# A change to a kernel

A Trainium2 kernel in Tile for eight cores. Each change is traced through the code before it is run; then its result is given, and at the end why.

## The inputs

From the reference program:

~~~python
kernel_name = 'mk_decoder_postln_d1_seqx_r4_0f1b91'
~~~

The reference program's inputs, by name, type and shape, before any split over the cores:

~~~text
x: bfloat16 [16, 256, 512]
ctx_2048: bfloat16 [16, 256, 512]
L0_attn_Wq: bfloat16 [512, 2048]
L0_attn_bq: bfloat16 [2048]
L0_attn_Wk: bfloat16 [512, 512]
L0_attn_bk: bfloat16 [512]
L0_attn_Wv: bfloat16 [512, 512]
L0_attn_bv: bfloat16 [512]
L0_attn_Wo: bfloat16 [2048, 512]
L0_attn_bo: bfloat16 [512]
L0_xattn_w: bfloat16 [512]
L0_xattn_u: bfloat16 [512]
L0_ffn_W: bfloat16 [512, 512]
L0_ffn_bias: bfloat16 [512]
L0_ffn_rw1: bfloat16 [64, 512]
L0_ffn_rb1: bfloat16 [64]
L0_ffn_rw2: bfloat16 [32, 64]
L0_ffn_rb2: bfloat16 [32]
L0_ffn_A: bfloat16 [16, 16, 512]
L0_ffn_B: bfloat16 [16, 512, 16]
L0_ffn_gates: bfloat16 [16]
~~~

## The kernel

This version passes the check below.

~~~python
import numpy as np
import ml_dtypes
import concourse.bass as bass
from concourse import mybir
from concourse.kernels.custom_comms.mesh import tile_mesh_allgather_device
BF = mybir.dt.bfloat16
F = mybir.dt.float32
U32 = mybir.dt.uint32
A = mybir.ActivationFunctionType
OP = mybir.AluOpType
RG = [list(range(8))]
SH = ("core_a", "core_b", "hbm")
H, HKV, D, G = 16, 4, 128, 4
SCALE = 0.25
EPS = 1e-5
SAFE = 2.0 ** 60
def input_shard_spec():
    return {"x": (SH, None, None), "ctx_2048": (SH, None, None)}
def _consts():
    d = np.arange(128)
    eye = np.eye(128)
    theta = 1.0 / 10000.0 ** (np.arange(0, 128, 2, dtype=np.float64) / 128)
    ang = np.arange(256)[None, :] * np.repeat(theta, 2)[:, None]
    sgn = np.where(d % 2 == 0, -1.0, 1.0)[:, None]
    e0 = np.zeros((128, 128))
    e0[0, :] = 1.0
    iota = np.broadcast_to(np.repeat(np.arange(16), 16)[None, :], (128, 256))
    return np.concatenate([eye, e0, np.cos(ang), sgn * np.sin(ang), iota],
                          axis=1).astype(ml_dtypes.bfloat16)
def kernel(tc, ins, outs):
    nc = tc.nc
    V, S, T, P, SY = nc.vector, nc.scalar, nc.tensor, nc.gpsimd, nc.sync
    with tc.sbuf_pool(name="cst", bufs=1) as cs, tc.sbuf_pool(name="wk", bufs=2) as wk, \
            tc.sbuf_pool(name="act", bufs=3) as ac, \
            tc.psum_pool(name="mm", bufs=3) as pm, tc.psum_pool(name="po", bufs=2) as po, \
            tc.psum_pool(name="tp", bufs=2) as tpp, tc.psum_pool(name="ch", bufs=1) as pch:
        S.preload_act_table_set("natural_log_exp_and_others")
        warm = cs.tile([128, 512], BF, name="warm")
        V.memset(warm[:], 0.0)
        csa = cs.tile([128, 256], BF, name="csa")
        csb = cs.tile([128, 768], BF, name="csb")
        tabs = nc.inline_tensor(_consts(), name="tables")
        SY.dma_start(out=csa[:], in_=tabs[:, 0:256])
        xT = cs.tile([128, 4, 512], BF, name="xT")
        wk_s = cs.tile([128, 4, 512], BF, tag="sA", name="wk_s")
        wk_d = ins["L0_attn_Wk"][:].rearrange("(n p) c -> p n c", p=128)
        SY.dma_start(out=wk_s[:, :, 0:256], in_=wk_d[:, :, 0:256])
        SY.dma_start_transpose(out=xT[:, :, 0:256], in_=ins["x"][0])
        SY.dma_start(out=wk_s[:, :, 256:512], in_=wk_d[:, :, 256:512])
        SY.dma_start_transpose(out=xT[:, :, 256:512], in_=ins["x"][1])
        vec = cs.tile([32, 128], BF, name="vec")
        P.memset(vec[:], 0.0)
        P.dma_start(out=vec[16:20, :], in_=ins["L0_attn_bk"][:].rearrange("(h d) -> h d", d=128))
        P.dma_start(out=vec[0:16, :], in_=ins["L0_attn_bq"][:].rearrange("(h d) -> h d", d=128))
        P.dma_start(out=vec[20:24, :], in_=ins["L0_xattn_w"][:].rearrange("(h d) -> h d", d=128))
        P.dma_start(out=vec[24:28, :], in_=ins["L0_xattn_u"][:].rearrange("(h d) -> h d", d=128))
        P.dma_start(out=vec[28:29, 0:64], in_=ins["L0_ffn_rb1"][:].unsqueeze(0))
        wv_s = cs.tile([128, 4, 512], BF, tag="sB", name="wv_s")
        SY.dma_start(out=wv_s[:], in_=ins["L0_attn_Wv"][:].rearrange("(n p) c -> p n c", p=128))
        SY.dma_start(out=csb[:], in_=tabs[:, 256:1024])
        bvr = cs.tile([128, 512], BF, name="bvr")
        P.dma_start(out=bvr[:], in_=ins["L0_attn_bv"][:].unsqueeze(0).to_broadcast([128, 512]))
        bor = cs.tile([128, 512], BF, name="bor")
        P.dma_start(out=bor[:], in_=ins["L0_attn_bo"][:].unsqueeze(0).to_broadcast([128, 512]))
        rowb = cs.tile([128, 512], BF, name="rowb")
        V.memset(rowb[:], 0.0)
        P.dma_start(out=rowb[0:1, :], in_=ins["L0_ffn_bias"][:].unsqueeze(0))
        rw2 = cs.tile([32, 64], BF, name="rw2")
        P.dma_start(out=rw2[:], in_=ins["L0_ffn_rw2"][:])
        rg = cs.tile([128, 2, 16], BF, name="rg")
        P.dma_start(out=rg[64:65, 0, :], in_=ins["L0_ffn_rb2"][0:16].unsqueeze(0))
        P.dma_start(out=rg[64:65, 1, :], in_=ins["L0_ffn_gates"][:].unsqueeze(0))
        wq_s = cs.tile([128, 4, 4, 512], BF, tag="bA", name="wq_s")
        for g in range(4):
            SY.dma_start(out=wq_s[:, g], in_=ins["L0_attn_Wq"][:, g * 512:(g + 1) * 512].rearrange("(n p) c -> p n c", p=128))
        wo_s = cs.tile([128, 16, 512], BF, tag="bB", name="wo_s")
        xn = cs.tile([128, 4, 512], BF, name="xn")
        vT = cs.tile([128, 4, 512], BF, name="vT")
        wT = cs.tile([128, 4, 512], BF, name="wT")
        aT = cs.tile([128, 4, 256], BF, name="aT")
        r1T = cs.tile([128, 4, 64], BF, name="r1T")
        bsb = cs.tile([128, 16, 4, 16], BF, name="bsb")
        def wo_load(q):
            SY.dma_start(out=wo_s[:, q * 4:(q + 1) * 4, :], in_=ins["L0_attn_Wo"][q * 512:(q + 1) * 512, :].rearrange("(n p) c -> p n c", p=128))
        def late_loads(k):
            if k == -1:
                SY.dma_start(out=xn[:], in_=ins["x"][:].flatten_outer_dims().rearrange("(n p) c -> p n c", p=128))
            elif k in (2, 3):
                wo_load(k * 2 - 4)
                wo_load(k * 2 - 3)
            elif k == 4:
                SY.dma_start_transpose(out=vT[:], in_=ins["ctx_2048"][:].flatten_outer_dims())
            elif k == 5:
                SY.dma_start_transpose(out=wT[:], in_=ins["L0_ffn_W"][:])
            elif k == 6:
                SY.dma_start_transpose(out=r1T[:], in_=ins["L0_ffn_rw1"][:])
                SY.dma_start_transpose(out=aT[:], in_=ins["L0_ffn_A"][:].flatten_outer_dims())
            elif k == 7:
                SY.dma_start(out=bsb[:], in_=ins["L0_ffn_B"][:].rearrange("e (p j) r -> p e j r", j=4))
        def ix(t, i):
            if isinstance(i, int):
                return t[:, i]
            v = t[:, bass.ds(i, 1)]
            names = " ".join("abcd"[:len(v.shape) - 2])
            return v.rearrange(f"p o {names} -> p (o {names.split()[0]}) {' '.join(names.split()[1:])}")
        eye, e0 = (csa[:, i * 128:(i + 1) * 128] for i in range(2))
        cosb, sgnb = (csb[:, 256 * i:256 * (i + 1)] for i in range(2))
        iota = csb[:, 512:768]
        def rep(tab, n):
            return tab.unsqueeze(1).to_broadcast([128, n, 256])
        def mm(shape=(128, 512), dt=F):
            return pm.tile(list(shape), dt, tag="mm", name="mm")
        def ch(shape=(128, 512), dt=F):
            return pch.tile(list(shape), dt, tag="ch", name="ch")
        wp = mm()
        for i in range(10):
            T.matmul(wp[:], lhsT=warm[:, 0:128], rhs=warm[:], start=(i == 0), stop=(i == 9))
        epst = cs.tile([128, 1], F, name="epst")
        V.memset(epst[:], EPS)
        vp = tpp.tile([128, 32], BF, tag="tp", name="vp")
        T.transpose(vp[:], vec[:], eye[0:32, 0:32])
        vc = cs.tile([128, 32], F, name="vc")
        V.tensor_copy(out=vc[:], in_=vp[:])
        cn = cs.tile([128, 4], F, name="cn")
        V.tensor_tensor(out=cn[:], in0=vc[:, 20:24], in1=vc[:, 24:28], op=OP.add)
        V.tensor_scalar(out=cn[:], in0=cn[:], scalar1=-1.0, scalar2=None, op0=OP.mult)
        kr = cs.tile([128, 4, 512], BF, name="kr")
        def swapped(dst, src):
            SY.dma_start(out=dst[0:128:2], in_=src[1:128:2])
            return SY.dma_start(out=dst[1:128:2], in_=src[0:128:2]).ins
        def rope(out, src, sw):
            V.tensor_tensor(out=out, in0=src[:], in1=rep(cosb, 4), op=OP.mult)
            V.tensor_tensor(out=sw[:], in0=sw[:], in1=rep(sgnb, 4), op=OP.mult)
            return V.tensor_tensor(out=out, in0=out, in1=sw[:], op=OP.add).ins
        def proj(b, lhs, bias):
            qb = ac.tile([128, 4, 256], BF, tag="qb", name="qb")
            qw = ac.tile([128, 4, 256], BF, tag="qw", name="qw")
            for jp in range(2):
                p = mm((128, 2, 256))
                for jj in range(2):
                    j = jp * 2 + jj
                    for c in range(4):
                        T.matmul(p[:, jj, :], lhsT=lhs(c, j), rhs=xT[:, c, b * 256:(b + 1) * 256], start=(c == 0), stop=(c == 3))
                    S.activation(out=qb[:, j, :], in_=p[:, jj, :], func=A.Identity, bias=vc[:, bias + j:bias + j + 1])
            return qb, qw, swapped(qw, qb)
        def kproj(b):
            kb, kw, last = proj(b, lambda c, j: wk_s[:, c, j * 128:(j + 1) * 128], 16)
            rope(kr[:, :, b * 256:(b + 1) * 256], kb, kw)
            return last
        va = cs.tile([128, 4, 4, 130], BF, name="va")
        P.memset(va[:, :, :, 128:130], 1.0)
        def vproj(tt):
            p = mm()
            for c in range(4):
                T.matmul(p[:], lhsT=xT[:, c, tt * 128:(tt + 1) * 128], rhs=wv_s[:, c, :], start=(c == 0), stop=(c == 3))
            V.tensor_tensor(out=va[:, tt, :, 0:128], in0=p[:].rearrange("p (j d) -> p j d", j=4),
                            in1=bvr[:].rearrange("p (j d) -> p j d", j=4), op=OP.add)
        bp = cs.tile([128, 2, 128, 4], BF, name="bp")
        r2 = cs.tile([128, 16], BF, name="r2")
        hs = [cs.tile([128, 128], BF, name=f"hs{k}") for k in range(2)]
        def prep_ffn():
            for hf in range(2):
                tp = tpp.tile([128, 4, 128], BF, tag="tp", name="tpB")
                for o4 in range(4):
                    src = wk.tile([128, 128], BF, tag="bsrc", name="bsrc")
                    P.tensor_copy(out=src[:].rearrange("p (e r) -> p e r", r=16), in_=bsb[:, hf * 8:(hf + 1) * 8, o4, :])
                    T.transpose(tp[:, o4, :], src[:], eye)
                S.activation(out=bp[:, hf].rearrange("p a j -> p j a"), in_=tp[:], func=A.Copy)
            tp = tpp.tile([64, 32], BF, tag="tp", name="tpR")
            T.transpose(tp[:], rw2[:], eye[0:32, 0:32])
            P.memset(r2[64:128, :], 0.0)
            V.tensor_copy(out=r2[0:64, :], in_=tp[:, 0:16])
            V.tensor_tensor(out=r2[64:65, :], in0=rg[64:65, 0, :], in1=rg[64:65, 1, :], op=OP.add)
            for k in range(2):
                P.memset(hs[k][64:128, :], 0.0)
                P.memset(hs[k][64:65, :], 1.0)
        qr = cs.tile([128, 8, 4, 256], BF, name="qr")
        mark = {}
        def qproj(b, g):
            qb, qw, last = proj(b, lambda c, j: wq_s[:, g, c, j * 128:(j + 1) * 128], g * 4)
            with tc.issue_after(last):
                late_loads(b * 4 + g)
            mark[b, g] = rope(qr[:, b * 4 + g], qb, qw)
        on = cs.tile([128, 4, 16, 128], BF, name="on")
        rl = cs.tile([128, 2, 4, 2, 4], F, name="rl")
        oTs = {}
        def attn(b, g):
            P0 = ac.tile([128, 4, 256], BF, tag="P0", name="P0", bufs=2)
            P1 = ac.tile([128, 4, 128], BF, tag="P1", name="P1", bufs=2)
            q = qr[:, b * 4 + g]
            s0 = b * 256
            for jp in range(2):
                p = mm((128, 2, 256))
                for jj in range(2):
                    T.matmul(p[:, jj], lhsT=kr[:, jp * 2 + jj, s0:s0 + 128], rhs=q[:, jp * 2 + jj, :], start=True, stop=True)
                S.activation(out=P0[:, jp * 2:jp * 2 + 2, :], in_=p[:], func=A.Exp, scale=SCALE)
            P.affine_select(out=P0[:, :, 0:128], in_=P0[:, :, 0:128], pattern=[[0, 4], [1, 128]], compare_op=OP.is_ge, fill=0.0, base=0, channel_multiplier=-1)
            p = mm((128, 4, 128))
            for j in range(4):
                T.matmul(p[:, j], lhsT=kr[:, j, s0 + 128:s0 + 256], rhs=q[:, j, 128:256], start=True, stop=True)
            S.activation(out=P1[:], in_=p[:], func=A.Exp, scale=SCALE)
            P.affine_select(out=P1[:], in_=P1[:], pattern=[[0, 4], [1, 128]], compare_op=OP.is_ge, fill=0.0, base=0, channel_multiplier=-1)
            for th in range(2):
                if g == 0:
                    oTs[b * 2 + th] = ac.tile([128, 16, 128], BF, tag="oT", name="oT")
                for jp in range(2):
                    o = po.tile([128, 2, 256], F, tag="o", name="o")
                    for jj in range(2):
                        j = jp * 2 + jj
                        T.matmul(o[:, jj, 0:129], lhsT=P0[:, j, th * 128:(th + 1) * 128], rhs=va[:, b * 2, j, 0:129], start=True, stop=(th == 0))
                        if th == 1:
                            T.matmul(o[:, jj, 0:129], lhsT=P1[:, j, :], rhs=va[:, b * 2 + 1, j, 0:129], start=False, stop=True)
                    r = rl[:, b, g, th, jp * 2:jp * 2 + 2]
                    V.reciprocal(r, o[:, :, 128])
                    V.tensor_tensor(out=on[:, b * 2 + th, g * 4 + jp * 2:g * 4 + jp * 2 + 2, :], in0=o[:, :, 0:128],
                                    in1=r.unsqueeze(2).to_broadcast([128, 2, 128]), op=OP.mult)
                SY.dma_start_transpose(out=oTs[b * 2 + th][:, g * 4:g * 4 + 4, :],
                                       in_=on[:, b * 2 + th, g * 4:g * 4 + 4, :].rearrange("p h d -> p (h d)"))
        def slow_attn(b, g):
            q = ix(qr, b * 4 + g)
            for th in range(2):
                ns = th + 1
                ss = ac.tile([128, 4, 256], F, tag="ss", name="ss", bufs=1)
                for st in range(ns):
                    p = ch((128, 4, 128))
                    for j in range(4):
                        T.matmul(p[:, j], lhsT=q[:, j, th * 128:(th + 1) * 128], rhs=kr[:, j, bass.ds(b * 256 + st * 128, 128)],
                                 start=True, stop=True)
                    S.activation(out=ss[:, :, st * 128:(st + 1) * 128], in_=p[:], func=A.Copy, scale=SCALE)
                diag = ss[:, :, th * 128:(th + 1) * 128]
                P.affine_select(out=diag, in_=diag, pattern=[[0, 4], [-1, 128]], compare_op=OP.is_ge, fill=-1e30, base=0, channel_multiplier=1)
                mx = ac.tile([128, 4], F, tag="mx", name="mx", bufs=1)
                V.tensor_reduce(out=mx[:], in_=ss[:, :, 0:ns * 128], axis=mybir.AxisListType.X, op=OP.max)
                V.tensor_tensor(out=ss[:, :, 0:ns * 128], in0=ss[:, :, 0:ns * 128],
                                in1=mx[:].unsqueeze(2).to_broadcast([128, 4, ns * 128]), op=OP.subtract)
                pn = ac.tile([128, 4, 256], BF, tag="P0", name="pn", bufs=2)
                S.activation(out=pn[:, :, 0:ns * 128], in_=ss[:, :, 0:ns * 128], func=A.Exp)
                pt = ac.tile([128, 2, 4, 128], BF, tag="qb", name="pt")
                for st in range(ns):
                    tp = tpp.tile([128, 4, 128], BF, tag="tp", name="tps")
                    for j in range(4):
                        T.transpose(tp[:, j, :], pn[:, j, st * 128:(st + 1) * 128], eye)
                    V.tensor_copy(out=pt[:, st], in_=tp[:])
                for jp in range(2):
                    o = po.tile([128, 2, 256], F, tag="o", name="os")
                    for jj in range(2):
                        j = jp * 2 + jj
                        for st in range(ns):
                            T.matmul(o[:, jj, 0:129], lhsT=pt[:, st, j, :], rhs=ix(va, b * 2 + st)[:, j, 0:129],
                                     start=(st == 0), stop=(st == ns - 1))
                    r = ac.tile([128, 2], F, tag="rs", name="rs", bufs=1)
                    V.reciprocal(r[:], o[:, :, 128])
                    V.tensor_tensor(out=on[:, bass.ds(b * 2 + th, 1), bass.ds(g * 4 + jp * 2, 2), :].rearrange("p o j d -> p (o j) d"),
                                    in0=o[:, :, 0:128], in1=r[:].unsqueeze(2).to_broadcast([128, 2, 128]), op=OP.mult)
        def softmax_flag():
            flat = rl[:].rearrange("p a b c d -> p (a b c d)")
            ex = wk.tile([128, 2], F, tag="ex", name="ex")
            V.tensor_reduce(out=ex[:, 0:1], in_=flat, axis=mybir.AxisListType.X, op=OP.max)
            V.tensor_reduce(out=ex[:, 1:2], in_=flat, axis=mybir.AxisListType.X, op=OP.min)
            bad = wk.tile([128, 2], BF, tag="bad", name="bad")
            V.tensor_scalar(out=bad[:, 0:1], in0=ex[:, 0:1], scalar1=SAFE, scalar2=None, op0=OP.is_gt)
            V.tensor_scalar(out=bad[:, 1:2], in0=ex[:, 1:2], scalar1=1.0 / SAFE, scalar2=None, op0=OP.is_lt)
            bads = wk.tile([128, 8, 2], BF, tag="bads", name="bads")
            tile_mesh_allgather_device(tc, bads[:], bad[:], "R p f -> S p R f", replica_groups=RG)
            return bads
        def flag_value(bads):
            pf = ch((1, 16))
            T.matmul(pf[:], lhsT=va[:, 0, 0, 128:129], rhs=bads[:].rearrange("p r f -> p (r f)"), start=True, stop=True)
            fl = wk.tile([1, 1], F, tag="fl", name="fl")
            V.tensor_reduce(out=fl[:], in_=pf[:], axis=mybir.AxisListType.X, op=OP.add)
            fi = wk.tile([1, 1], mybir.dt.int32, tag="flag", name="flag")
            V.tensor_copy(out=fi[:], in_=fl[:])
            return nc.values_load(fi[0:1, 0:1], min_val=0, max_val=2048)
        def ln(ps, out, fast=False):
            st = wk.tile([128, 6], F, tag="st", name="st")
            mv = wk.tile([128, 2], F, tag="mv", name="mv")
            V.bn_stats(out=st[:], in_=ps)
            V.bn_aggr(out=mv[:], in_=st[:])
            lv = wk.tile([128, 1], F, tag="lv", name="lv")
            S.activation(out=lv[:], in_=mv[:, 1:2], func=A.Ln, bias=epst[:])
            rs = wk.tile([128, 1], F, tag="rs", name="rs")
            S.activation(out=rs[:], in_=lv[:], func=A.Exp, scale=-0.5)
            if fast:
                V.tensor_scalar(out=out, in0=ps, scalar1=mv[:, 0:1], scalar2=rs[:], op0=OP.subtract, op1=OP.mult)
            else:
                nm = wk.tile([128, 1], F, tag="nm", name="nm")
                V.scalar_tensor_tensor(out=nm[:], in0=mv[:, 0:1], scalar=-1.0, in1=rs[:], op0=OP.mult, op1=OP.mult)
                S.activation(out=out, in_=ps, func=A.Identity, scale=rs[:], bias=nm[:])
        x1a = cs.tile([128, 4, 512], BF, tag="sA", name="x1a")
        x1Ta = cs.tile([128, 4, 4, 128], BF, name="x1Ta")
        def attn_mm(tt, wo=None):
            fast = wo is None
            wo = wo_s if fast else wo
            p = mm()
            T.matmul(p[:], lhsT=eye, rhs=ix(xn, tt), start=True, stop=False)
            if fast:
                oT = oTs[tt]
            else:
                oT = ac.tile([128, 16, 128], BF, tag="oT", name="oTs")
                for q in range(2):
                    tp = tpp.tile([128, 8, 128], BF, tag="tp", name="tpo")
                    for i in range(8):
                        T.transpose(tp[:, i, :], ix(on, tt)[:, q * 8 + i, :], eye)
                    S.activation(out=oT[:, q * 8:q * 8 + 8, :], in_=tp[:], func=A.Copy)
            for h in range(16):
                T.matmul(p[:], lhsT=oT[:, h, :], rhs=wo[:, h, :], start=False, stop=(h == 15))
            return p
        def attn_ln(tt, p):
            x1 = ix(x1a, tt)
            ln(p[:], x1, fast=isinstance(tt, int) and tt == 3)
            tp = tpp.tile([128, 4, 128], BF, tag="tp", name="tpx")
            for c in range(4):
                T.transpose(tp[:, c, :], x1[:, c * 128:(c + 1) * 128], eye)
            if isinstance(tt, int) and tt < 2:
                S.activation(out=ix(x1Ta, tt), in_=tp[:], func=A.Copy)
            else:
                V.tensor_copy(out=ix(x1Ta, tt), in_=tp[:])
        def attn_out(tt):
            attn_ln(tt, attn_mm(tt))
        prev = {}
        x2a = cs.tile([128, 4, 512], BF, tag="sB", name="x2a")
        x2 = [x2a[:, tt, :] for tt in range(4)]
        x2T = [cs.tile([128, 4, 128], BF, name=f"x2T_{tt}") for tt in range(4)]
        def wkv(tt):
            b, th = tt // 2, tt % 2
            o_ = wk.tile([128, 4, 129], F, tag="ob", name="ob")
            p_ = wk.tile([128, 4, 129], BF, tag="pb", name="pb")
            q_ = wk.tile([128, 4, 129], BF, tag="qbs", name="qbs")
            a2 = wk.tile([128, 4, 129], F, tag="a2", name="a2")
            e2 = wk.tile([128, 4, 129], BF, tag="e2", name="e2")
            ev = wk.tile([128, 4, 129], BF, tag="ev", name="ev")
            P.memset(a2[:, :, 0:1], 0.0)
            for t_, init, pv in zip((o_, ev, e2), (-1e38, 0.0, 0.0), prev.get(b, (None,) * 3)):
                if th == 0:
                    P.memset(t_[:, :, 0:1], init)
                else:
                    P.tensor_copy(out=t_[:, :, 0:1], in_=pv[:, :, 128:129])
            prev[b] = (o_, p_, q_)
            k = x1Ta[:, tt]
            v = vT[:, :, tt * 128:(tt + 1) * 128]
            dl = wk.tile([128, 4, 128], F, tag="dl", name="dl")
            gg = wk.tile([128, 4, 128], F, tag="gg", name="gg")
            ff = wk.tile([128, 4, 128], BF, tag="ff", name="ff")
            t1 = wk.tile([128, 4, 128], BF, tag="t1", name="t1")
            t2 = wk.tile([128, 4, 128], BF, tag="t2", name="t2")
            lt = wk.tile([128, 4, 128], F, tag="lt", name="lt")
            rc = wk.tile([128, 4, 128], BF, tag="rc", name="rc")
            y = wk.tile([128, 4, 128], BF, tag="y", name="y")
            nh = 2
            VP = P if tt < 2 else V
            w_ = 4 // nh
            for hh in range(nh):
                cc = slice(hh * w_, (hh + 1) * w_)
                for c in range(hh * w_, (hh + 1) * w_):
                    V.tensor_tensor_scan(out=o_[:, c, 1:129], data0=k[:, c, :], data1=vc[:, 20 + c:21 + c].to_broadcast([128, 128]),
                                         initial=o_[:, c, 0:1], op0=OP.max, op1=OP.add)
                VP.tensor_tensor(out=dl[:, cc], in0=k[:, cc], in1=o_[:, cc, 0:128], op=OP.subtract)
                S.activation(out=a2[:, cc, 1:129], in_=dl[:, cc], func=A.Exp, scale=-1.0)
                VP.tensor_scalar(out=gg[:, cc], in0=dl[:, cc], scalar1=0.0, scalar2=None, op0=OP.min)
                S.activation(out=e2[:, cc, 1:129], in_=gg[:, cc], func=A.Exp)
                for c in range(hh * w_, (hh + 1) * w_):
                    S.activation(out=ff[:, c, :], in_=dl[:, c, :], func=A.Exp, scale=-1.0, bias=cn[:, c:c + 1])
            for hh in range(nh):
                cc = slice(hh * w_, (hh + 1) * w_)
                def flat(t_):
                    return t_[:, cc].rearrange("p c t -> p (c t)")
                V.tensor_scalar(out=a2[:, cc, 1:129], in0=a2[:, cc, 1:129], scalar1=1.0, scalar2=None, op0=OP.min)
                V.tensor_tensor_scan(out=flat(q_), data0=flat(a2), data1=flat(e2), initial=0.0, op0=OP.mult, op1=OP.add)
                VP.tensor_scalar(out=ff[:, cc], in0=ff[:, cc], scalar1=1e13, scalar2=None, op0=OP.min)
                V.tensor_tensor(out=t2[:, cc], in0=ff[:, cc], in1=q_[:, cc, 0:128], op=OP.mult)
                S.activation(out=lt[:, cc], in_=t2[:, cc], func=A.Ln, bias=1.0)
                S.activation(out=rc[:, cc], in_=lt[:, cc], func=A.Exp, scale=-1.0)
                P.tensor_tensor(out=ev[:, cc, 1:129], in0=e2[:, cc, 1:129], in1=v[:, cc], op=OP.mult)
                V.tensor_tensor_scan(out=flat(p_), data0=flat(a2), data1=flat(ev), initial=0.0, op0=OP.mult, op1=OP.add)
                V.tensor_tensor(out=t1[:, cc], in0=ff[:, cc], in1=p_[:, cc, 0:128], op=OP.mult)
                P.tensor_tensor(out=t1[:, cc], in0=t1[:, cc], in1=v[:, cc], op=OP.add)
            for hh in range(nh):
                cc = slice(hh * w_, (hh + 1) * w_)
                V.tensor_tensor(out=y[:, cc], in0=t1[:, cc], in1=rc[:, cc], op=OP.mult)
            p = ch() if tt < 2 else mm()
            T.matmul(p[:], lhsT=eye, rhs=x1a[:, tt], start=True, stop=False)
            for c in range(4):
                T.matmul(p[:, c * 128:(c + 1) * 128], lhsT=y[:, c, :], rhs=eye, start=False, stop=(c == 3))
            ln(p[:], x2[tt][:], fast=(tt == 3))
            tp = tpp.tile([128, 4, 128], BF, tag="tp", name="tpy")
            for c in range(4):
                T.transpose(tp[:, c, :], x2[tt][:, c * 128:(c + 1) * 128], eye)
            if tt < 3:
                S.activation(out=x2T[tt][:], in_=tp[:], func=A.Copy)
            else:
                V.tensor_copy(out=x2T[tt][:], in_=tp[:])
        o_dram = outs[0][:].rearrange("(r b) (h q) c -> b h q r c", b=2, h=2)
        evs = [None]
        def ffn(tt):
            xk = x2T[tt]
            mc = ch if tt % 2 == 0 else mm
            ph = mc((64, 128))
            for c in range(4):
                T.matmul(ph[:], lhsT=r1T[:, c, :], rhs=xk[:, c, :], start=(c == 0), stop=(c == 3))
            hb = wk.tile([64, 128], F, tag="hb", name="hb")
            hm = wk.tile([64, 128], F, tag="hm", name="hm")
            V.tensor_scalar(out=hm[:], in0=ph[:], scalar1=vc[0:64, 28:29], scalar2=-40.0, op0=OP.add, op1=OP.max)
            V.tensor_scalar(out=hb[:], in0=ph[:], scalar1=vc[0:64, 28:29], scalar2=None, op0=OP.add)
            S.activation(out=hm[:], in_=hm[:], func=A.Exp, scale=-1.0)
            S.activation(out=hm[:], in_=hm[:], func=A.Ln, bias=1.0)
            S.activation(out=hm[:], in_=hm[:], func=A.Exp, scale=-1.0)
            hv = hs[tt % 2]
            V.tensor_tensor(out=hv[0:64, :], in0=hb[:], in1=hm[:], op=OP.mult)
            pl = mc((128, 16))
            T.matmul(pl[:], lhsT=hv[:], rhs=r2[:], start=True, stop=True)
            m8 = wk.tile([128, 8], F, tag="m8", name="m8")
            i8 = wk.tile([128, 8], U32, tag="i8", name="i8")
            V.max(out=m8[:], in_=pl[:])
            sw = wk.tile([128, 4], F, tag="sw", name="sw")
            S.activation(out=sw[:, 2:3], in_=m8[:, 0:1], func=A.Exp, scale=-1.0, bias=m8[:, 1:2])
            S.activation(out=sw[:, 3:4], in_=sw[:, 2:3], func=A.Ln, bias=1.0)
            S.activation(out=sw[:, 0:1], in_=sw[:, 3:4], func=A.Exp, scale=-1.0)
            V.max_index(out=i8[:], in_max=m8[:], in_values=pl[:])
            fi = wk.tile([128, 2], F, tag="fi", name="fi")
            V.tensor_copy(out=fi[:], in_=i8[:, 0:2])
            V.tensor_tensor(out=sw[:, 1:2], in0=sw[:, 0:1], in1=sw[:, 2:3], op=OP.mult)
            def base():
                pb_ = po.tile([128, 512], F, tag="o", name="pb")
                for c in range(4):
                    T.matmul(pb_[:], lhsT=xk[:, c, :], rhs=wT[:, c, :], start=(c == 0), stop=False)
                T.matmul(pb_[:], lhsT=eye, rhs=x2[tt][:], start=False, stop=False)
                T.matmul(pb_[:], lhsT=e0, rhs=rowb[:], start=False, stop=False)
                return pb_
            pb_ = base()
            pa = mc((128, 2, 128))
            for hf in range(2):
                for c in range(4):
                    T.matmul(pa[:, hf, :], lhsT=aT[:, c, hf * 128:(hf + 1) * 128], rhs=xk[:, c, :], start=(c == 0), stop=(c == 3))
            xa = wk.tile([128, 2, 128], BF, tag="xa", name="xa")
            S.activation(out=xa[:], in_=pa[:], func=A.Copy)
            c0 = wk.tile([128, 256], BF, tag="c0", name="c0")
            c1 = wk.tile([128, 256], BF, tag="c1", name="c1")
            V.tensor_scalar(out=c0[:], in0=iota, scalar1=fi[:, 0:1], scalar2=sw[:, 0:1], op0=OP.is_equal, op1=OP.mult)
            V.tensor_scalar(out=c1[:], in0=iota, scalar1=fi[:, 1:2], scalar2=sw[:, 1:2], op0=OP.is_equal, op1=OP.mult)
            pc = mc((128, 2, 128))
            for hf in range(2):
                T.matmul(pc[:, hf, :], lhsT=c0[:, hf * 128:(hf + 1) * 128], rhs=eye, start=True, stop=False)
                T.matmul(pc[:, hf, :], lhsT=c1[:, hf * 128:(hf + 1) * 128], rhs=eye, start=False, stop=True)
            wx = wk.tile([128, 2, 128], BF, tag="wx", name="wx")
            V.tensor_tensor(out=wx[:], in0=xa[:], in1=pc[:], op=OP.mult)
            for hf in range(2):
                T.matmul(pb_[:], lhsT=wx[:, hf, :], rhs=bp[:, hf].rearrange("p a j -> p (a j)"), start=False, stop=(hf == 1))
            ln(pb_[:], mines[tt][:], fast=(tt == 3))
        mines = [cs.tile([128, 512], BF, name=f"mine{tt}") for tt in range(4)]
        def send(tt, tag):
            mine = mines[tt]
            if tt % 2 == 0:
                evs[0] = cs.tile([128, 2, 8, 512], BF, tag=tag, name=f"every{tt}")
            every = evs[0][:, tt % 2]
            tile_mesh_allgather_device(tc, every, mine[:], "R p f -> S p R f", replica_groups=RG)
            SY.dma_start(out=o_dram[tt // 2, tt % 2], in_=every)
        kproj(0)
        last = kproj(1)
        with tc.issue_after(last):
            late_loads(-1)
        vproj(0)
        vproj(1)
        qproj(0, 0)
        vproj(2)
        vproj(3)
        qproj(0, 1)
        qproj(0, 2)
        for tt in range(4):
            P.tensor_tensor(out=xn[:, tt, :], in0=xn[:, tt, :], in1=bor[:], op=OP.add)
        attn(0, 0)
        qproj(0, 3)
        attn(0, 1)
        qproj(1, 0)
        attn(0, 2)
        qproj(1, 1)
        attn(0, 3)
        qproj(1, 2)
        attn_ln(0, attn_mm(0))
        qproj(1, 3)
        attn_ln(1, attn_mm(1))
        attn(1, 0)
        attn(1, 1)
        wkv(0)
        attn(1, 2)
        with tc.issue_after(mark[1, 3]):
            prep_ffn()
        attn(1, 3)
        bads = softmax_flag()
        attn_ln(2, attn_mm(2))
        wkv(1)
        attn_ln(3, attn_mm(3))
        wkv(2)
        ffn(0)
        send(0, "bA")
        wkv(3)
        ffn(1)
        send(1, "bA")
        ffn(2)
        send(2, "bB")
        ffn(3)
        flag = flag_value(bads)
        send(3, "bB")
        with tc.If(flag > 0):
            w2 = cs.tile([128, 16, 512], BF, tag="bA", name="wo_again")
            SY.dma_start(out=w2[:], in_=ins["L0_attn_Wo"][:].rearrange("(n p) c -> p n c", p=128))
            with tc.For_i(0, 2) as b:
                with tc.For_i(0, 4) as g:
                    slow_attn(b, g)
            with tc.For_i(0, 4) as t:
                attn_ln(t, attn_mm(t, w2))
            for tt in range(4):
                wkv(tt)
                ffn(tt)
                send(tt, "bB")
~~~

## The check

Each version is built for the chip and then run in the instruction-level simulator with its race detector on. The run must end, and the outputs must be finite and agree with the reference within bounds. A version can fail by a data race, a semaphore race, a deadlock, NaN or inf, wrong values, a read of memory that it has not written, or a refusal by the build. The simulator fills memory that was never written with NaN and refuses most reads of bytes that still belong to an earlier tile. Tile gives a tile its slot at its first write; tiles of one tag take their slots in the order in which the code first writes them, while other ready work may be reordered; a deadlock over slots is found when the kernel is built.

## Change 1, to the kernel above

~~~diff
--- before.py
+++ after.py
@@ -3,6 +3,7 @@
 import concourse.bass as bass
 from concourse import mybir
 from concourse.kernels.custom_comms.mesh import tile_mesh_allgather_device
+from concourse.libnrt import PhysicalAddress, get_dma_mask_from_physical, logical_to_physical_core_id
 BF = mybir.dt.bfloat16
 F = mybir.dt.float32
 U32 = mybir.dt.uint32
@@ -16,6 +17,10 @@
 SAFE = 2.0 ** 60
 def input_shard_spec():
     return {"x": (SH, None, None), "ctx_2048": (SH, None, None)}
+def _route(arm, rank):
+    first = arm.logical - arm.logical % 8
+    src, dst = (logical_to_physical_core_id(first + r, arm.node_id_4, trn_type="TRN2") for r in (rank, 0))
+    return PhysicalAddress.from_phys(dst), get_dma_mask_from_physical(src, dst)
 def _consts():
     d = np.arange(128)
     eye = np.eye(128)
@@ -454,6 +459,22 @@
             every = evs[0][:, tt % 2]
             tile_mesh_allgather_device(tc, every, mine[:], "R p f -> S p R f", replica_groups=RG)
             SY.dma_start(out=o_dram[tt // 2, tt % 2], in_=every)
+        def send_all():
+            ev = [cs.tile([128, 2, 8, 512], BF, tag=t, name=f"gathered_{t}") for t in ("bA", "bB")]
+            every = [ev[tt // 2][:, tt % 2] for tt in range(4)]
+            with tc.collective(replica_groups=RG, shared_outs=[e[:] for e in ev], sems=4) as cc:
+                for arm in tc.SwitchCoreId([mybir.EngineType.Pool], n=512):
+                    rank = arm.logical % 8
+                    to, mask = _route(arm, rank)
+                    for tt in range(4):
+                        cc.remote_dma(every[tt][:, rank, :], mines[tt][:], remote_sem=cc.sems[tt],
+                                      pid=to.pnc, routing_id=to.rid, dma_engine_mask=mask)
+                    if rank == 0:
+                        total = sum(_route(arm, r)[1].bit_count() for r in range(8))
+                        for tt in range(4):
+                            cc.wait_inc(cc.sems[tt], total, acquire=[every[tt]])
+            for tt in range(4):
+                SY.dma_start(out=o_dram[tt // 2, tt % 2], in_=every[tt])
         kproj(0)
         last = kproj(1)
         with tc.issue_after(last):
@@ -491,15 +512,12 @@
         attn_ln(3, attn_mm(3))
         wkv(2)
         ffn(0)
-        send(0, "bA")
         wkv(3)
         ffn(1)
-        send(1, "bA")
         ffn(2)
-        send(2, "bB")
         ffn(3)
         flag = flag_value(bads)
-        send(3, "bB")
+        send_all()
         with tc.If(flag > 0):
             w2 = cs.tile([128, 16, 512], BF, tag="bA", name="wo_again")
             SY.dma_start(out=w2[:], in_=ins["L0_attn_Wo"][:].rearrange("(n p) c -> p n c", p=128))
~~~

### Trace

1. The hunks, in order.
 - The import adds `PhysicalAddress`, `get_dma_mask_from_physical` and `logical_to_physical_core_id`.
 - `_route(arm, rank)` maps `rank` and the constant 0 to physical cores, and returns an address and an engine mask.
 - `send_all` adds two tiles, `gathered_bA` and `gathered_bB`, each [128, 2, 8, 512] BF, on tags `bA` and `bB`. It adds one collective with four semaphores, remote DMAs on Pool, a wait, and four SY stores.
 - The main sequence drops `send(0..3)` and calls `send_all()` after `flag_value(bads)`. The `send` in the `If` body stays.

2. Space and slots. A gathered tile holds 2·8·512·2 = 16,384 bytes per partition. The old tag `bA` tile `wq_s` is 4·4·512·2 = 16,384 bytes. Tag `bB`'s `wo_s` is 16·512·2 = 16,384 bytes. Nothing grows. With `bufs=1`, `gathered_bA` follows `wq_s`, whose last reader is `qproj(1, 3)`, and `gathered_bB` follows `wo_s`, whose last reader is `attn_mm(3)`. Both readers are written before `send_all()`. In the `If`, `w2` on `bA` follows `gathered_bA`, whose last readers are the SY stores for tt 0 and 1. No later instruction needs an old holder, so no slot cycle shows.

3. Shapes. `ev[tt // 2][:, tt % 2]` gives for tt = 0 `ev[0][:, 0]`, for tt = 1 `ev[0][:, 1]`, for tt = 3 `ev[1][:, 1]`, each [128, 8, 512]. `every[tt][:, rank, :]` is [128, 512], equal to `mines[tt][:]` in shape and dtype. Rank 7 is the last index of a dim of 8. The store takes [128, 8, 512] into `o_dram[tt // 2, tt % 2]`, whose axes are q, r, c, as `send` did. No index leaves its tile.

4. Sources. Does each `mines[tt]` hold data before the remote DMA? `ffn(tt)` ends with `ln(pb_[:], mines[tt][:], fast=(tt == 3))`, and all four calls precede `send_all()`. The list `mines` is built before any call to `ffn`. The DMA goes SBUF to SBUF, so no PSUM operand meets it. Those bytes are written.

5. Semaphore counts. Every arm issues four remote DMAs, one on each of `cc.sems[0..3]`. The rank 0 arm forms `total = sum(_route(arm, r)[1].bit_count() for r in range(8))`, the engines in the eight masks. The Trainium skill says of DMA that each participating engine posts a strongly ordered +1 after its data, so the full count means that all the data landed. If a remote DMA posts one increment for each engine of its mask, eight senders reach exactly `total` on each semaphore. tt = 0 and tt = 3 use different semaphores, so no increment of one can meet the wait of the other. How `remote_dma` counts is in an unprinted helper; the printed sum is consistent with its mask.

6. Slot readiness across cores. Can rank 5 write into rank 0's `bA` bytes while rank 0 still reads `wq_s`? The collective is given both tiles in `shared_outs`, and a collective has ready signals that its peers wait for. The printed lines leave the rest to it; no fault is established here.

7. Destinations. Which core receives what? `_route` runs `for r in (rank, 0)`. For rank 0 this gives src 0, dst 0; for rank 3, src 3, dst 0; for rank 7, src 7, dst 0. The destination does not depend on a loop over peers. Each arm issues one transfer per tt, to core 0. Core 0 therefore receives columns 0 to 7 of all four gathers. Cores 1 to 7 receive nothing: no arm names any of them as `to`.

8. Readers of those bytes. The removed path used `"R p f -> S p R f"`, which gave every core S all eight R blocks, and then `SY.dma_start(out=o_dram[tt // 2, tt % 2], in_=every)` ran on every core. The new stores stand outside the `SwitchCoreId` loop and outside `if rank == 0`:
 `for tt in range(4): SY.dma_start(out=o_dram[tt // 2, tt % 2], in_=every[tt])`.
 They thus run on all eight cores. On core 3, `in_=every[0]` reads 8·512·2 = 8,192 bytes per partition of `gathered_bA`.

9. Could another line fill those bytes on core 3 under that name? Only `cc.remote_dma` writes `every[tt]`. There is no memset, no local copy, and core 3's own block goes to core 0, not to itself. The physical bytes were last written by the `wq_s` loads for `bA` and by the `wo_load` calls for `bB`. Those are bytes of an earlier tile. Declaring the tiles in `shared_outs` moves no data.

10. Could the store on core 3 be excused because only core 0's result matters? The read itself happens on core 3 in the same program, whichever core's output is compared. The simulator refuses most reads of bytes that still belong to an earlier tile. If the slot were instead treated as fresh, the bytes would be NaN. No printed guard limits the store to core 0.

11. Waits lost with the removed block. The four allgathers ordered each core's own store after its arrivals. Now `wait_inc` stands only in the rank 0 arm, so cores 1 to 7 hold no arrival wait. As nothing arrives there, this adds no race over arriving data on their side. `flag_value(bads)` uses the earlier gather and is untouched. In the `If` body `send(0, "bB")` makes its own tile after `gathered_bB`; that path runs only on a raised flag.

12. Forecast. Space, shapes, sources and the counts on core 0 hold as printed. The fault met on every schedule is that cores 1 to 7 store `every[tt]`, which no core ever wrote for them, over slots that held `wq_s` and `wo_s`. It should appear first at the SY store on a core other than 0, as a read of bytes that hold another tile. Stale weights in an output would be the milder form. A pass remains only if the simulated memory of the other cores is not examined.

Verdict before the run: it reads memory that it has not written, or goes out of bounds (chance of passing: 23 in 100).

### Result

The version read memory that it had not written, or went out of bounds.

~~~text
concourse.bass_interp.WorkerFailure: Worker process crashed during simulation: 4 (exit code 1), 5 (exit code 1), 6 (exit code 1), 7 (exit code 1), 8 (exit code 1)
Worker 4 raised RuntimeError: Attempt to read data for sbuf tensor gathered_bA_1679 (id: 255) accessed memory that's potentially conflicting with
- wq_s_149 (line 78, id: 18)
(The other workers' errors are in this exception's `raised`, and on stderr.)
~~~

## Trying a fix

Steps 7 to 10 found this fault: worker 4's refused read of `gathered_bA_1679` (id 255) meets `wq_s_149` (line 78, id 18), the earlier `bA` holder. Every core needs all eight blocks and its own counts before its stores.

~~~diff
--- before.py
+++ after.py
@@ -18,7 +18,7 @@
 def input_shard_spec():
     return {"x": (SH, None, None), "ctx_2048": (SH, None, None)}
-def _route(arm, rank):
+def _route(arm, rank, peer):
     first = arm.logical - arm.logical % 8
-    src, dst = (logical_to_physical_core_id(first + r, arm.node_id_4, trn_type="TRN2") for r in (rank, 0))
+    src, dst = (logical_to_physical_core_id(first + r, arm.node_id_4, trn_type="TRN2") for r in (rank, peer))
     return PhysicalAddress.from_phys(dst), get_dma_mask_from_physical(src, dst)
 def _consts():
@@ -466,12 +466,12 @@
                 for arm in tc.SwitchCoreId([mybir.EngineType.Pool], n=512):
                     rank = arm.logical % 8
-                    to, mask = _route(arm, rank)
+                    for peer in range(8):
+                        to, mask = _route(arm, rank, peer)
+                        for tt in range(4):
+                            cc.remote_dma(every[tt][:, rank, :], mines[tt][:], remote_sem=cc.sems[tt],
+                                          pid=to.pnc, routing_id=to.rid, dma_engine_mask=mask)
+                    total = sum(_route(arm, r, rank)[1].bit_count() for r in range(8))
                     for tt in range(4):
-                        cc.remote_dma(every[tt][:, rank, :], mines[tt][:], remote_sem=cc.sems[tt],
-                                      pid=to.pnc, routing_id=to.rid, dma_engine_mask=mask)
-                    if rank == 0:
-                        total = sum(_route(arm, r)[1].bit_count() for r in range(8))
-                        for tt in range(4):
-                            cc.wait_inc(cc.sems[tt], total, acquire=[every[tt]])
+                        cc.wait_inc(cc.sems[tt], total, acquire=[every[tt]])
             for tt in range(4):
                 SY.dma_start(out=o_dram[tt // 2, tt % 2], in_=every[tt])
~~~

Each core now receives eight blocks in each of four gathers, and each arm announces the engines of the eight routes that end at its own core, so its stores wait for them. Slots and tile sizes stay. The risks are 32 remote DMAs in each arm instead of 4, and a count that rests on one increment for each engine of a mask, also for a core's transfer to itself. A pass is somewhat more likely than not. Chance of passing: 66 in 100.

The patched version passed the check.

The run confirms that, with all eight blocks sent to each core, the stores pass; the patched version was not run on a chip. The patch cures the fault. It keeps one collective with four semaphores, but gives up the gather to core 0 alone. "Every core needs all eight blocks" holds only while the stores run on every core: no run shows that the check needs the other cores' outputs.

## Why change 1 failed

The rule that decides the case is that the simulator refuses most reads of bytes which still belong to an earlier tile, this one among them; it comes from the stated check. Before the change, `"R p f -> S p R f"` filled the gathered tile on every core before that core's store read it.

On a chip the same stores would copy old `Wq` values (tt 0 and 1) and old `Wo` values (tt 2 and 3) into `o_dram` on cores 1 to 7. Whether that reaches the result depends on which cores' outputs are compared, which the printed lines do not settle; such a run is not run.

The trace in hindsight. The forecast was right. Steps 7 to 9 decided it.

Step 11 is false in one clause: "so cores 1 to 7 hold no arrival wait." Where one arm declares a count, the join pads the other arms up to it, and a dependent after the join, such as these stores, waits for the largest total on every core. The finding is unaffected, because no wait supplies data.

Step 5's count and step 6's readiness rested on unprinted helpers. The patched version keeps the same way of counting and the same `shared_outs`, now with every core as a destination, and its pass supports both in the simulator. Step 10's doubt is settled: the printed message shows such a read refused when it is made, before any output is compared.

To carry over. When an allgather is replaced by a gather to one core, check that each reader of the gathered tile runs only on a core where the bytes it reads were written, by the gather or otherwise, since a store left outside the per-core arm reads the slot's earlier tile on a core where nothing filled them.
